# A change to a kernel

A Trainium2 kernel in raw Bass. Each change is traced through the code before it is run; then its result is given, and at the end why.

## The inputs

The reference program's inputs, by name, type and shape:

~~~text
x: float32 [8, 128, 512]
itok_B_2_6: int32 [8]
itok_B_0_2: int32 [8]
L0_cond_W_gate: float32 [1376, 512]
L0_cond_W_up: float32 [1376, 512]
L0_cond_W_down: float32 [512, 1376]
L0_cond_A_gate: float32 [1, 16, 16, 512]
L0_cond_B_gate: float32 [1, 16, 1376, 16]
L0_cond_A_up: float32 [1, 16, 16, 512]
L0_cond_B_up: float32 [1, 16, 1376, 16]
L0_cond_A_down: float32 [1, 16, 16, 1376]
L0_cond_B_down: float32 [1, 16, 512, 16]
L1_cond_W: float32 [512, 512]
L1_cond_lora_A: float32 [5, 512, 32]
L1_cond_lora_B_w: float32 [512, 32]
~~~

## The kernel

This version passes the check below. Lines that stand in the diff are not repeated here, as marked.

~~~python
from contextlib import ExitStack
import concourse.bass as bass
from concourse import mybir
F32 = mybir.dt.float32
F32R = mybir.dt.float32r
I32 = mybir.dt.int32
ALU = mybir.AluOpType
ACT = mybir.ActivationFunctionType
P = 128
SEQS = 8
TOK = SEQS * P
HALF = 512
HALVES = TOK // HALF
PER_HALF = HALF // P
H = 512
HC = H // P
F = 1376
FC = -(-F // P)
# ... lines 19 to 33 stand in the diff
            return ctx.enter_context(nc.sbuf_tensor(name, shape, dt))
        def sem(name):
            return ctx.enter_context(nc.semaphore(name))
        x_hi = sb("x_hi", [P, HC, TOK], F32R)
        x_lo = sb("x_lo", [P, HC, TOK], F32R)
        x_full = sb("x_full", [P, HC, TOK], F32)
        act_hi = sb("act_hi", [P, FC, TOK], F32R)
        act_lo = sb("act_lo", [P, FC, TOK], F32R)
# ... lines 42 to 62 stand in the diff
        b_one_stack = a_late[0:STACK, 2 * A1:2 * A1 + H]
        b_down_raw = b_raw[0:STACK, :, :].rearrange("p a (b c) -> p (a b) c", c=H)
# ... lines 65 to 76 stand in the diff
        b_loaded = [sem(f"b_loaded{s}") for s in range(2)]
        b_down_loaded = sem("b_down_loaded")
        b_one_loaded = sem("b_one_loaded")
        idx_step = sem("idx_step")
# ... lines 81 to 86 stand in the diff
        down_lo_ready = sem("down_lo_ready")
        one_hi_ready = sem("one_hi_ready")
        one_lo_ready = sem("one_lo_ready")
        a_gu_hi_ready = sem("a_gu_hi_ready")
        a_gu_lo_ready = sem("a_gu_lo_ready")
        a_down_hi_ready = sem("a_down_hi_ready")
        a_down_lo_ready = sem("a_down_lo_ready")
        a_one_hi_ready = sem("a_one_hi_ready")
        a_one_lo_ready = sem("a_one_lo_ready")
        b_hi_ready = sem("b_hi_ready")
        b_ready = sem("b_ready")
        b_down_hi_ready = sem("b_down_hi_ready")
        b_down_ready = sem("b_down_ready")
        b_one_hi_ready = sem("b_one_hi_ready")
        b_one_ready = sem("b_one_ready")
# ... lines 102 to 107 stand in the diff
        silu_done = sem("silu_done")
        mult_done = sem("mult_done")
        act_hi_ready = sem("act_hi_ready")
        act_lo_ready = sem("act_lo_ready")
        down_step_done = sem("down_step_done")
        down_done = sem("down_done")
        x1_ready = sem("x1_ready")
        x1_hi_ready = sem("x1_hi_ready")
        x1_lo_ready = sem("x1_lo_ready")
        out_done = sem("out_done")
# ... lines 118 to 123 stand in the diff
            return psum[:, 4 * s + 2:4 * s + 4, :]
        @block.sync
        def _(sp):
            def load_gate_up(f, slot):
# ... lines 128 to 134 stand in the diff
                sp.dma_start(w_raw[:, 1, slot * H:(slot + 1) * H],
# ... lines 136 to 161 stand in the diff
                sp.wait_ge(b_ready, f - 1)
                load_b(f, slot, seq)
            with sp.Fori(1, PAIRS) as pair:
                load_step(2 * pair, 0)
                load_step(2 * pair + 1, 1)
            load_step(FC - 1, 0)
            for f in range(2):
                if f == 0:
                    sp.wait_ge(w_lo_ready, PIECES + FC - 2)
                load_down(f, f)
            sp.wait_ge(w_lo_ready, PIECES + FC - 1)
            load_one(0, 0, 0)
# ... lines 174 to 180 stand in the diff
                load_down(f, f % 2)
            label = [sp.value_load(idx[0:1, 1, b:b + 1], min_val=0, max_val=LABELERS - 1) for b in range(SEQS)]
            sp.wait_ge(b_down_ready, 1)
            for b in range(SEQS):
                sp.dma_start(a_one_raw[:, b * P:(b + 1) * P],
                             a_one[bass.ds(label[b], 1), :, :].rearrange("i p n -> (i p) n")).then_inc(a_one_loaded, 16)
            sp.dma_start(b_one_raw, b_one).then_inc(b_one_loaded, 16)
            with sp.Fori(2, PAIRS) as pair:
                for s in range(2):
                    sp.wait_ge(down_lo_ready, 2 * pair + s - 1)
                    load_down(2 * pair + s, s)
            sp.wait_ge(down_lo_ready, FC - 2)
            load_down(FC - 1, 0)
            sp.wait_ge(down_lo_ready, FC - 1)
# ... lines 195 to 212 stand in the diff
            b_lo(FC - 1, 0)
            pool.wait_ge(b_down_hi_ready, 1)
# ... lines 215 to 222 stand in the diff
                                        ALU.add).then_inc(x_full_ready, 1)
            pool.wait_ge(x_full_ready, HC)
# ... lines 225 to 235 stand in the diff
            piece = 2 * H // PIECES
            def hi_of_weights(loads, f, slot):
                act.wait_ge(w_loaded[slot], loads)
                nc.scalar.copy(w_hi[:, slot, :], w_raw[:, slot, :]).then_inc(w_hi_ready, 1)
            def hi_of_b(pair, slot):
                act.wait_ge(b_loaded[slot], 16 * SEQS * (pair + 1))
# ... lines 242 to 253 stand in the diff
                nc.scalar.activation(silu, gate_banks(s).rearrange("p n c -> p (n c)"), ACT.Silu).then_inc(silu_done, 1)
            def hi_of_act(f, s):
# ... lines 256 to 277 stand in the diff
                act.wait_ge(gate_up_done, f)
                hi_of_weights(16 * (pair_of_next + (1 if s == 0 else 0)), f + 1, 1 - s)
                hi_of_b(pair_of_next, 1 - s)
                act.wait_ge(mult_done, f)
                activate(f, s)
                hi_of_act(f, s)
            with act.Fori(0, PAIRS - 1) as pair:
                step(2 * pair + 1, 1, pair + 1)
                step(2 * pair + 2, 0, pair + 1)
            step(FC - 2, 1, PAIRS)
            def hi_of_down(f, loads, slot):
                act.wait_ge(down_loaded[slot], loads)
                cols = slice(slot * H, (slot + 1) * H)
                nc.scalar.copy(w_hi[:, 1, cols], w_raw[:, 1, cols]).then_inc(down_hi_ready, 1)
            def hi_of_one(k, slot, half):
                act.wait_ge(one_loaded[k], 16)
                cols = slice(half * H, (half + 1) * H)
                nc.scalar.copy(w_hi[:, slot, cols], w_raw[:, slot, cols]).then_inc(one_hi_ready, 1)
            act.wait_ge(gate_up_done, FC - 1)
            hi_of_down(0, 16, 0)
            hi_of_down(1, 16, 1)
            act.wait_ge(mult_done, FC - 1)
            activate(FC - 1, 0)
            hi_of_act(FC - 1, 0)
            act.wait_ge(gate_up_done, FC)
            act.wait_ge(b_down_loaded, 16 * SEQS)
# ... lines 304 to 310 stand in the diff
                    hi_of_down(2 * pair + s, 16 * (pair + 1), s)
            act.wait_ge(down_step_done, FC - 2)
            hi_of_down(FC - 1, 16 * (PAIRS + 1), 0)
            act.wait_ge(a_one_loaded, 16 * SEQS)
            nc.scalar.copy(a_one_hi.rearrange("p k (b c) -> p k b c", b=SEQS),
                           a_one_raw.rearrange("p (b k c) -> p k b c", b=SEQS, k=HC)).then_inc(a_one_hi_ready, 1)
            act.wait_ge(b_one_loaded, 16)
            nc.scalar.copy(b_one_stack, b_one_raw).then_inc(b_one_hi_ready, 1)
            act.wait_ge(down_step_done, FC - 1)
            hi_of_one(2, 1, 1)
            for c in range(HC):
                act.wait_ge(x1_ready, c + 1)
# ... lines 323 to 329 stand in the diff
            def lo(out, raw, hi, ready):
                nc.vector.tensor_tensor(out, raw, hi.bitcast(F32), ALU.subtract).then_inc(ready, 1)
# ... lines 332 to 343 stand in the diff
                up = up_banks(s).rearrange("p n c -> p (n c)")
                nc.vector.tensor_tensor(up, silu, up, ALU.mult).then_inc(mult_done, 1)
            def lo_of_act(f, s):
                dve.wait_ge(act_hi_ready, f + 1)
                at = bass.ds(f, 1)
                nc.vector.tensor_tensor(act_lo[:, at, :].rearrange("p a n -> p (a n)"),
# ... lines 350 to 379 stand in the diff
                lo_of_weights(f + 1, 1 - s)
                multiply(f, s)
                lo_of_act(f, s)
            with dve.Fori(0, PAIRS - 1) as pair:
                step(2 * pair + 1, 1)
                step(2 * pair + 2, 0)
            step(FC - 2, 1)
            def lo_of_down(f, slot):
                dve.wait_ge(down_hi_ready, f + 1)
                cols = slice(slot * H, (slot + 1) * H)
                lo(w_lo[:, 1, cols], w_raw[:, 1, cols], w_hi[:, 1, cols], down_lo_ready)
            def lo_of_one(k, slot, half):
                dve.wait_ge(one_hi_ready, k + 1)
                cols = slice(half * H, (half + 1) * H)
                lo(w_lo[:, slot, cols], w_raw[:, slot, cols], w_hi[:, slot, cols], one_lo_ready)
            lo_of_down(0, 0)
            lo_of_down(1, 1)
            multiply(FC - 1, 0)
# ... lines 398 to 404 stand in the diff
            lo_of_down(FC - 1, 0)
            dve.wait_ge(a_one_hi_ready, 1)
# ... lines 407 to 427 stand in the diff
                (w_h, w_l), (v_h, v_l) = w_parts, v_parts
                for w, v in ((w_h, v_h), (w_h, v_l), (w_l, v_h)):
                    for n in range(HALVES):
# ... lines 431 to 490 stand in the diff
                    pe.wait_ge(act_lo_ready, FC)
# ... lines 492 to 498 stand in the diff
            def banks(c):
                return psum[:, bank_of(c):bank_of(c) + 2, :]
            def down_chunk(f, slot, c, first=False):
                cols = slice(slot * H + c * P, slot * H + (c + 1) * P)
                at = bass.ds(f, 1)
                return product(banks(c), (w_hi[:, 1, cols], w_lo[:, 1, cols]),
                               (act_hi[:, at, :].rearrange("p a n -> p (a n)"), act_lo[:, at, :].rearrange("p a n -> p (a n)")), first)
            def down_step(f, slot, first=False):
                pe.wait_ge(down_hi_ready, f + 1)
# ... lines 508 to 515 stand in the diff
            down_step(1, 1)
            with pe.Fori(1, PAIRS) as pair:
                down_step(2 * pair, 0)
# ... lines 519 to 529 stand in the diff
                cols = slice(half * H + o * P, half * H + (o + 1) * P)
                product(banks(o), (w_hi[:, slot, cols], w_lo[:, slot, cols]), (x_hi[:, k, :], x_lo[:, k, :]), k == 0)
            pe.wait_ge(a_one_hi_ready, 1)
            pe.wait_ge(a_one_lo_ready, 1)
            for k in range(HC):
                pe.wait_ge(one_hi_ready, k + 1)
                pe.wait_ge(one_lo_ready, k + 1)
# ... lines 537 to 543 stand in the diff
                    one_chunk(k, o)
# ... lines 545 to 562 stand in the diff
    import concourse.bacc as bacc
    from concourse.bass_utils import run_bass_kernel_spmd
    def padded(a, axis):
        pad = [(0, 0)] * a.ndim
        pad[axis] = (0, FP - F)
        return np.pad(a, pad)
    gate_up = np.stack([padded(np.asarray(w), 0).reshape(FC, P, HC, P) for w in (L0_cond_W_gate, L0_cond_W_up)])
    gate_up = gate_up.transpose(1, 4, 3, 0, 2).reshape(FC, P, 2 * H)
    down = padded(np.asarray(L0_cond_W_down), 1).T.reshape(FC, P, H)
    one = np.asarray(L1_cond_W).T
    a_gate_up = np.concatenate([np.asarray(L0_cond_A_gate)[0], np.asarray(L0_cond_A_up)[0]], 1)
    a_gate_up = a_gate_up.reshape(ADAPTERS, GROUP, HC, P).transpose(0, 3, 2, 1).reshape(ADAPTERS, P, HC * GROUP)
# ... lines 575 to 593 stand in the diff
    host = {name: np.ascontiguousarray(a) for name, a in host.items()}
    aps = [nc.dram_tensor(name, a.shape, mybir.dt.from_np(a.dtype), kind="ExternalInput").ap() for name, a in host.items()]
    out_t = nc.dram_tensor("out_t", (H, TOK), F32, kind="ExternalOutput").ap()
    gated_lora_mlp_then_lora_linear(nc, *aps, out_t)
    result = run_bass_kernel_spmd(nc, [host], core_ids=[0])
    return result.results[0]["out_t"].T.reshape(SEQS, P, H)
~~~

## The check

Each version is built for the chip and then run in the instruction-level simulator with its race detector on. The run must end, and the outputs must be finite and agree with the reference within bounds. A version can fail by a data race, a semaphore race, a deadlock, NaN or inf, wrong values, a read of memory that it has not written, or a refusal by the build. The simulator fills memory that was never written with NaN and refuses most reads of bytes that still belong to an earlier tile.

## Change 1, to the kernel above

~~~diff
--- before.py
+++ after.py
@@ -19,15 +19,19 @@
 FP = FC * P
 RANK = 16
 GROUP = 32
+PAIR = 2 * P
+PAIRS_OF_SEQS = SEQS // 2
 STACK = 3 * GROUP
 ADAPTERS = 16
 LABELERS = 5
 LORA_SCALE = 0.5
+X_PIECES = HC + 1
 PIECES = HC
 PAIRS = (FC - 1) // 2
+WARM_UP = 8
 def bank_of(c):
     return (6 + 2 * c) % 8
-def gated_lora_mlp_then_lora_linear(nc, x_t, adapter, labeler, w_gate_up, w_down, w_one, a_gate_up, a_down, a_one,
+def gated_lora_mlp_then_lora_linear(nc, x_t, adapter, labeler, own, w_gate_up, w_down, w_one, a_gate_up, a_down, a_one,
                                     b_gate_up, b_down, b_one, out_t):
     with ExitStack() as ctx:
         def sb(name, shape, dt):
@@ -42,21 +46,25 @@
         w_raw = sb("w_raw", [P, 2, 2 * H], F32)
         w_hi = sb("w_hi", [P, 2, 2 * H], F32R)
         w_lo = sb("w_lo", [P, 2, 2 * H], F32R)
-        b_raw = sb("b_raw", [P, 2, SEQS * 2 * P], F32)
-        b_stack = sb("b_stack", [STACK, 2, SEQS * 2 * P], F32R)
+        b_raw = sb("b_raw", [P, 2, PAIRS_OF_SEQS * 2 * P], F32)
+        b_stack = sb("b_stack", [STACK, 2, PAIRS_OF_SEQS * 2 * P], F32R)
         a_late = sb("a_late", [P, FC * SEQS * GROUP], F32R)
-        t_stack = sb("t_stack", [STACK, TOK], F32R)
+        t_full = [sb(f"t_full{g}", [GROUP, TOK], F32) for g in range(2)]
+        t_stacks = [sb(f"t_stack{g}", [STACK, TOK], F32R) for g in range(2)]
+        t_stack = t_stacks[0]
+        own_sb = sb("own_sb", [GROUP, HALVES, PAIR], F32)
+        warm = sb("warm", [P, HALF], mybir.dt.bfloat16)
         idx_raw = sb("idx_raw", [1, 2, SEQS], I32)
         idx_wrap = sb("idx_wrap", [1, 2, SEQS], I32)
         idx_sum = sb("idx_sum", [1, 2, SEQS], I32)
         idx = sb("idx", [1, 2, SEQS], I32)
         psum = ctx.enter_context(nc.psum_tensor("psum", [P, 8, HALF], F32))
         silu = x_full[:, HC - 1, :]
-        a_gu_raw = x_full[:, 0, :]
+        a_gu_raw = b_raw[:, 1, :]
         a_down_raw = x_full[:, 1:3, :].rearrange("p a b -> p (a b)")[:, 0:SEQS * FC * RANK]
         a_gu_hi = act_hi[:, FC - 1, :].rearrange("p (k c) -> p k c", k=HC)
         a_gu_lo = act_lo[:, FC - 1, :].rearrange("p (k c) -> p k c", k=HC)
-        a_down_hl = a_late[:, :].rearrange("p (f b c) -> p f b c", f=FC, b=SEQS)
+        a_down_hl = a_late[:, :].rearrange("p (f c) -> p f c", f=FC)
         A1 = HC * SEQS * GROUP
         a_one_hi = a_late[:, 0:A1].rearrange("p (k c) -> p k c", k=HC)
         a_one_lo = a_late[:, A1:2 * A1].rearrange("p (k c) -> p k c", k=HC)
@@ -65,12 +73,15 @@
         b_down_stack = b_stack[:, :, :].rearrange("p a (b c) -> p (a b) c", c=H)
         a_one_raw = b_raw[:, 0, 0:A1]
         b_one_raw = b_raw[0:STACK, 1, 0:H]
-        x_loaded = [sem(f"x_loaded{k}") for k in range(HC)]
+        x_loaded = [sem(f"x_loaded{i}") for i in range(X_PIECES)]
         w0_loaded = [sem(f"w0_loaded{k}") for k in range(HC)]
         w_loaded = [sem(f"w_loaded{s}") for s in range(2)]
         down_loaded = [sem(f"down_loaded{s}") for s in range(2)]
         one_loaded = [sem(f"one_loaded{k}") for k in range(HC)]
         idx_loaded = sem("idx_loaded")
+        own_loaded = sem("own_loaded")
+        warm_set = sem("warm_set")
+        warm_done = sem("warm_done")
         a_gu_loaded = sem("a_gu_loaded")
         a_down_loaded = sem("a_down_loaded")
         a_one_loaded = sem("a_one_loaded")
@@ -81,6 +92,7 @@
         x_hi_ready = sem("x_hi_ready")
         x_lo_ready = sem("x_lo_ready")
         x_full_ready = sem("x_full_ready")
+        t_full_ready = sem("t_full_ready")
         w_hi_ready = sem("w_hi_ready")
         w_lo_ready = sem("w_lo_ready")
         down_hi_ready = sem("down_hi_ready")
@@ -102,6 +114,9 @@
         t_done = sem("t_done")
         t_hi_ready = sem("t_hi_ready")
         t_again_ready = sem("t_again_ready")
+        t_down_left = sem("t_down_left")
+        t_one_hi_ready = sem("t_one_hi_ready")
+        t_one_lo_ready = sem("t_one_lo_ready")
         t_lo_ready = sem("t_lo_ready")
         gate_done = sem("gate_done")
         gate_up_done = sem("gate_up_done")
@@ -118,6 +133,9 @@
         out_ready = sem("out_ready")
         stored = sem("stored")
         block = ctx.enter_context(nc.Block())
+        x_pieces = [[slice(0, HALF), slice(HALF, TOK)]] + [[slice(0, TOK)]] * (HC - 1)
+        out_pieces = [(o, slice(n * HALF, (n + 1) * HALF)) for o in range(HC) for n in range(HALVES)]
+        out_pieces[-1:] = [(HC - 1, slice(TOK - HALF, TOK - PAIR)), (HC - 1, slice(TOK - PAIR, TOK))]
         def gate_banks(s):
             return psum[:, 4 * s:4 * s + 2, :]
         def up_banks(s):
@@ -128,7 +146,7 @@
                 sp.dma_start(w_raw[:, slot, :], w_gate_up[bass.ds(f, 1), :, :].rearrange("a p n -> (a p) n")).then_inc(w_loaded[slot], 16)
             def load_b(f, slot, seq):
                 for b in range(SEQS):
-                    sp.dma_start(b_raw[0:STACK, slot, b * 2 * P:(b + 1) * 2 * P],
+                    sp.dma_start(b_raw[b % 2:STACK:2, slot, b // 2 * 2 * P:(b // 2 + 1) * 2 * P],
                                  b_gate_up[bass.ds(seq[b], 1), bass.ds(f, 1), :, :].rearrange("i f p n -> (i f p) n")
                                  ).then_inc(b_loaded[slot], 16)
             def load_down(f, slot):
@@ -136,26 +154,27 @@
                              w_down[bass.ds(f, 1), :, :].rearrange("a p n -> (a p) n")).then_inc(down_loaded[slot], 16)
             def load_one(k, slot, half):
                 sp.dma_start(w_raw[:, slot, half * H:(half + 1) * H], w_one[k * P:(k + 1) * P, :]).then_inc(one_loaded[k], 16)
-            sp.dma_start(idx_raw[:, 0, :], adapter).then_inc(idx_loaded, 16)
-            sp.dma_start(idx_raw[:, 1, :], labeler).then_inc(idx_loaded, 16)
             piece = 2 * H // PIECES
+            i = 0
             for k in range(HC):
                 sp.dma_start(w_raw[:, 0, k * piece:(k + 1) * piece],
                              w_gate_up[0, :, k * piece:(k + 1) * piece]).then_inc(w0_loaded[k], 16)
-                sp.dma_start(x_full[:, k, :], x_t[k * P:(k + 1) * P, :]).then_inc(x_loaded[k], 16)
+                for tok in x_pieces[k]:
+                    sp.dma_start(x_full[:, k, tok], x_t[k * P:(k + 1) * P, tok]).then_inc(x_loaded[i], 16)
+                    i += 1
             sp.wait_ge(idx_step, 3)
             seq = [sp.value_load(idx[0:1, 0, b:b + 1], min_val=0, max_val=ADAPTERS - 1) for b in range(SEQS)]
-            sp.wait_ge(x_lo_ready, 1)
             for b in range(SEQS):
                 sp.dma_start(a_gu_raw[:, b * P:(b + 1) * P],
                              a_gate_up[bass.ds(seq[b], 1), :, :].rearrange("i p n -> (i p) n")).then_inc(a_gu_loaded, 16)
+            load_gate_up(1, 1)
             load_b(0, 0, seq)
-            load_gate_up(1, 1)
-            load_b(1, 1, seq)
-            sp.wait_ge(x_lo_ready, 3)
+            sp.wait_ge(x_lo_ready, X_PIECES - 1)
             for b in range(SEQS):
                 sp.dma_start(a_down_raw[:, b * FC * RANK:(b + 1) * FC * RANK],
                              a_down[bass.ds(seq[b], 1), :, :].rearrange("i p n -> (i p) n")).then_inc(a_down_loaded, 16)
+            sp.wait_ge(a_gu_lo_ready, 4)
+            load_b(1, 1, seq)
             def load_step(f, slot):
                 sp.wait_ge(w_lo_ready, f + PIECES - 2)
                 load_gate_up(f, slot)
@@ -174,7 +193,7 @@
             load_one(1, 0, 1)
             sp.wait_ge(b_ready, FC)
             for b in range(SEQS):
-                sp.dma_start(b_down_raw[:, b, :],
+                sp.dma_start(b_down_raw[b % 2:STACK:2, b // 2, :],
                              b_down[bass.ds(seq[b], 1), :, :].rearrange("i p n -> (i p) n")).then_inc(b_down_loaded, 16)
             for f in (2, 3):
                 sp.wait_ge(down_lo_ready, f - 1)
@@ -195,18 +214,21 @@
             load_one(2, 1, 1)
             sp.wait_ge(down_lo_ready, FC)
             load_one(3, 1, 0)
-            for o in range(HC):
-                for n in range(HALVES):
-                    sp.wait_ge(out_ready, HALVES * o + n + 1)
-                    sp.dma_start(out_t[o * P:(o + 1) * P, n * HALF:(n + 1) * HALF],
-                                 x_full[:, o, n * HALF:(n + 1) * HALF]).then_inc(stored, 16)
-            sp.wait_ge(stored, 16 * HC * HALVES)
+            for i, (o, tok) in enumerate(out_pieces):
+                sp.wait_ge(out_ready, i + 1)
+                sp.dma_start(out_t[o * P:(o + 1) * P, tok], x_full[:, o, tok]).then_inc(stored, 16)
+            sp.wait_ge(stored, 16 * len(out_pieces))
         @block.gpsimd
         def _(pool):
             def b_lo(f, slot):
                 pool.wait_ge(b_hi_ready, f + 1)
                 last = b_stack[2 * GROUP:STACK, slot, :]
                 nc.gpsimd.tensor_tensor(last, b_raw[2 * GROUP:STACK, slot, :], last.bitcast(F32), ALU.subtract).then_inc(b_ready, 1)
+            nc.gpsimd.memset(warm[:, :], 1.0).then_inc(warm_set, 1)
+            pool.dma_start(idx_raw[:, 0, :], adapter).then_inc(idx_loaded, 16)
+            pool.dma_start(idx_raw[:, 1, :], labeler).then_inc(idx_loaded, 16)
+            pool.dma_start(own_sb[:, :, :].rearrange("p n c -> p (n c)"), own).then_inc(own_loaded, 16)
+            pool.wait_ge(warm_set, 1)
             with pool.Fori(0, PAIRS) as pair:
                 b_lo(2 * pair, 0)
                 b_lo(2 * pair + 1, 1)
@@ -215,8 +237,7 @@
             last = b_down_stack[2 * GROUP:STACK, :, :]
             nc.gpsimd.tensor_tensor(last, b_down_raw[2 * GROUP:STACK, :, :], last.bitcast(F32), ALU.subtract).then_inc(b_down_ready, 1)
             pool.wait_ge(b_down_ready, 1)
-            pool.wait_ge(a_gu_lo_ready, 1)
-            pool.wait_ge(a_down_lo_ready, 1)
+            pool.wait_ge(a_down_lo_ready, 2)
             pool.wait_ge(mult_done, FC)
             for k in range(HC):
                 nc.gpsimd.tensor_tensor(x_full[:, k, :], x_hi[:, k, :].bitcast(F32), x_lo[:, k, :].bitcast(F32),
@@ -225,11 +246,21 @@
             pool.wait_ge(b_one_hi_ready, 1)
             last = b_one_stack[2 * GROUP:STACK, :]
             nc.gpsimd.tensor_tensor(last, b_one_raw[2 * GROUP:STACK, :], last.bitcast(F32), ALU.subtract).then_inc(b_one_ready, 1)
-        def sequences_of_quadrant(banks, j):
-            return banks[GROUP * j:GROUP * (j + 1), :, j * P:(j + 1) * P]
         def in_stack(part, j):
             rows = t_stack[GROUP * part:GROUP * (part + 1), :].rearrange("p (n c) -> p n c", n=HALVES)
             return rows[:, :, j * P:(j + 1) * P]
+        def t_of_sequences(j):
+            return t_banks[GROUP * j:GROUP * (j + 1), :, j * P:(j + 1) * P]
+        def t_of_pairs(q):
+            return t_banks[GROUP * q:GROUP * (q + 1), :, q // 2 * PAIR:(q // 2 + 1) * PAIR]
+        def a_gu_columns(part, g, s):
+            return part.rearrange("p k (q g r s) -> p k q g r s", g=2, r=RANK, s=2)[:, :, :, g, :, s]
+        def a_gu_loaded_columns(g, s):
+            return a_gu_raw.rearrange("p (q s k g r) -> p k q s g r", s=2, k=HC, g=2, r=RANK)[:, :, :, s, g, :]
+        def a_down_loaded_columns(s):
+            return a_down_raw.rearrange("p (q s f r) -> p f q s r", s=2, f=FC, r=RANK)[:, :, :, s, :]
+        def a_down_parts(ap_of_columns, part, s):
+            return ap_of_columns.rearrange("p f (q h r s) -> p f q h r s", h=2, r=RANK, s=2)[:, :, :, part, :, s]
         t_banks = psum[:, bank_of(HC - 1):bank_of(HC - 1) + 2, :]
         @block.scalar
         def _(act):
@@ -242,12 +273,16 @@
                 nc.scalar.copy(b_stack[:, slot, :], b_raw[0:STACK, slot, :]).then_inc(b_hi_ready, 1)
             def hi_of_tile(hi, raw, ready):
                 nc.scalar.copy(hi, raw).then_inc(ready, 1)
-            def hi_of_t(use):
-                act.wait_ge(t_done, use + 1)
+            def hi_of_t(use, g):
+                act.wait_ge(t_full_ready, use + 1)
+                nc.scalar.copy(t_stacks[g][0:GROUP, :], t_full[g][:, :]).then_inc(t_hi_ready, 1)
+                nc.scalar.copy(t_stacks[g][2 * GROUP:STACK, :], t_full[g][:, :]).then_inc(t_again_ready, 1)
+            def hi_of_last_t():
+                act.wait_ge(t_done, 3)
                 for j in range(PER_HALF):
-                    nc.scalar.activation(in_stack(0, j), sequences_of_quadrant(t_banks, j), ACT.Copy,
-                                         scale=LORA_SCALE).then_inc(t_hi_ready, 1)
-                act.wait_ge(t_hi_ready, PER_HALF * (use + 1))
+                    nc.scalar.activation(in_stack(0, j), t_of_sequences(j), ACT.Copy,
+                                         scale=LORA_SCALE).then_inc(t_one_hi_ready, 1)
+                act.wait_ge(t_one_hi_ready, PER_HALF)
                 nc.scalar.copy(t_stack[2 * GROUP:STACK, :], t_stack[0:GROUP, :].bitcast(F32)).then_inc(t_again_ready, 1)
             def activate(f, s):
                 act.wait_ge(gate_done, f + 1)
@@ -256,22 +291,27 @@
                 act.wait_ge(mult_done, f + 1)
                 nc.scalar.copy(act_hi[:, bass.ds(f, 1), :].rearrange("p a n -> p (a n)"),
                                up_banks(s).rearrange("p n c -> p (n c)")).then_inc(act_hi_ready, 1)
+            i = 0
             for k in range(HC):
                 act.wait_ge(w0_loaded[k], 16)
                 cols = slice(k * piece, (k + 1) * piece)
                 nc.scalar.copy(w_hi[:, 0, cols], w_raw[:, 0, cols]).then_inc(w_hi_ready, 1)
-                act.wait_ge(x_loaded[k], 16)
-                nc.scalar.copy(x_hi[:, k, :], x_full[:, k, :]).then_inc(x_hi_ready, 1)
+                for tok in x_pieces[k]:
+                    act.wait_ge(x_loaded[i], 16)
+                    nc.scalar.copy(x_hi[:, k, tok], x_full[:, k, tok]).then_inc(x_hi_ready, 1)
+                    i += 1
             act.wait_ge(a_gu_loaded, 16 * SEQS)
-            nc.scalar.copy(a_gu_hi.rearrange("p k (b c) -> p k b c", b=SEQS),
-                           a_gu_raw.rearrange("p (b k c) -> p k b c", b=SEQS, k=HC)).then_inc(a_gu_hi_ready, 1)
+            for g in range(2):
+                for s in range(2):
+                    nc.scalar.copy(a_gu_columns(a_gu_hi, g, s), a_gu_loaded_columns(g, s)).then_inc(a_gu_hi_ready, 1)
+            hi_of_weights(16, 1, 1)
             hi_of_b(0, 0)
-            hi_of_weights(16, 1, 1)
-            hi_of_t(0)
+            act.wait_ge(a_down_loaded, 16 * SEQS)
+            for s in range(2):
+                nc.scalar.copy(a_down_parts(a_down_hl, 0, s), a_down_loaded_columns(s)).then_inc(a_down_hi_ready, 1)
             hi_of_b(0, 1)
-            act.wait_ge(a_down_loaded, 16 * SEQS)
-            nc.scalar.copy(a_down_hl[:, :, :, 0:RANK],
-                           a_down_raw.rearrange("p (b f c) -> p f b c", b=SEQS, f=FC)).then_inc(a_down_hi_ready, 1)
+            hi_of_t(0, 0)
+            hi_of_t(1, 1)
             activate(0, 0)
             hi_of_act(0, 0)
             def step(f, s, pair_of_next):
@@ -304,7 +344,7 @@
             nc.scalar.copy(b_down_stack, b_down_raw).then_inc(b_down_hi_ready, 1)
             hi_of_one(0, 0, 0)
             hi_of_one(1, 0, 1)
-            hi_of_t(1)
+            hi_of_t(2, 0)
             with act.Fori(1, PAIRS) as pair:
                 for s in range(2):
                     act.wait_ge(down_step_done, 2 * pair + s - 1)
@@ -323,7 +363,7 @@
                 nc.scalar.copy(x_hi[:, c, :], x_full[:, c, :]).then_inc(x1_hi_ready, 1)
             act.wait_ge(down_done, HC)
             hi_of_one(3, 1, 0)
-            hi_of_t(2)
+            hi_of_last_t()
         @block.vector
         def _(dve):
             piece = 2 * H // PIECES
@@ -332,12 +372,18 @@
             def lo_of_weights(f, slot):
                 dve.wait_ge(w_hi_ready, f + PIECES)
                 lo(w_lo[:, slot, :], w_raw[:, slot, :], w_hi[:, slot, :], w_lo_ready)
-            def lo_of_t(use):
+            def t_of_group(out, q):
+                half_pairs = out.rearrange("p (n c) -> p n c", n=HALVES)[:, :, q // 2 * PAIR:(q // 2 + 1) * PAIR]
+                return nc.vector.scalar_tensor_tensor(half_pairs, t_of_pairs(q), LORA_SCALE, own_sb[:, :, :], ALU.mult, ALU.mult)
+            def lo_of_t(use, g):
+                dve.wait_ge(t_hi_ready, use + 1)
+                lo(t_stacks[g][GROUP:2 * GROUP, :], t_full[g][:, :], t_stacks[g][0:GROUP, :], t_lo_ready)
+            def lo_of_last_t():
                 for j in range(PER_HALF):
-                    dve.wait_ge(t_hi_ready, PER_HALF * use + j + 1)
-                    nc.vector.scalar_tensor_tensor(in_stack(1, j), sequences_of_quadrant(t_banks, j), LORA_SCALE,
+                    dve.wait_ge(t_one_hi_ready, j + 1)
+                    nc.vector.scalar_tensor_tensor(in_stack(1, j), t_of_sequences(j), LORA_SCALE,
                                                    in_stack(0, j).bitcast(F32), ALU.mult, ALU.subtract
-                                                   ).then_inc(t_lo_ready, 1)
+                                                   ).then_inc(t_one_lo_ready, 1)
             def multiply(f, s):
                 dve.wait_ge(silu_done, f + 1)
                 dve.wait_ge(gate_up_done, f + 1)
@@ -350,30 +396,43 @@
                                         up_banks(s).rearrange("p n c -> p (n c)"),
                                         act_hi[:, at, :].rearrange("p a n -> p (a n)").bitcast(F32),
                                         ALU.subtract).then_inc(act_lo_ready, 1)
-            dve.wait_ge(idx_loaded, 32)
-            for t, n in ((0, ADAPTERS), (1, LABELERS)):
-                last = nc.vector.tensor_scalar(idx_wrap[:, t, :], idx_raw[:, t, :], 0, n, ALU.is_lt, ALU.mult)
-            last.then_inc(idx_step, 1)
-            dve.wait_ge(idx_step, 1)
-            nc.vector.tensor_tensor(idx_sum[:, :, :], idx_raw[:, :, :], idx_wrap[:, :, :], ALU.add).then_inc(idx_step, 1)
-            dve.wait_ge(idx_step, 2)
-            for t, n in ((0, ADAPTERS), (1, LABELERS)):
-                last = nc.vector.tensor_scalar(idx[:, t, :], idx_sum[:, t, :], 0, n - 1, ALU.max, ALU.min)
-            last.then_inc(idx_step, 1)
+            def wrap_indices():
+                dve.wait_ge(idx_loaded, 32)
+                for t, n in ((0, ADAPTERS), (1, LABELERS)):
+                    last = nc.vector.tensor_scalar(idx_wrap[:, t, :], idx_raw[:, t, :], 0, n, ALU.is_lt, ALU.mult)
+                last.then_inc(idx_step, 1)
+                dve.wait_ge(idx_step, 1)
+                nc.vector.tensor_tensor(idx_sum[:, :, :], idx_raw[:, :, :], idx_wrap[:, :, :], ALU.add).then_inc(idx_step, 1)
+                dve.wait_ge(idx_step, 2)
+                for t, n in ((0, ADAPTERS), (1, LABELERS)):
+                    last = nc.vector.tensor_scalar(idx[:, t, :], idx_sum[:, t, :], 0, n - 1, ALU.max, ALU.min)
+                last.then_inc(idx_step, 1)
+            i = 0
             for k in range(HC):
                 dve.wait_ge(w_hi_ready, k + 1)
                 cols = slice(k * piece, (k + 1) * piece)
                 lo(w_lo[:, 0, cols], w_raw[:, 0, cols], w_hi[:, 0, cols], w_lo_ready)
-                dve.wait_ge(x_hi_ready, k + 1)
-                lo(x_lo[:, k, :], x_full[:, k, :], x_hi[:, k, :], x_lo_ready)
-            dve.wait_ge(a_gu_hi_ready, 1)
-            lo(a_gu_lo.rearrange("p k (b c) -> p k b c", b=SEQS), a_gu_raw.rearrange("p (b k c) -> p k b c", b=SEQS, k=HC),
-               a_gu_hi.rearrange("p k (b c) -> p k b c", b=SEQS), a_gu_lo_ready)
+                for tok in x_pieces[k]:
+                    dve.wait_ge(x_hi_ready, i + 1)
+                    lo(x_lo[:, k, tok], x_full[:, k, tok], x_hi[:, k, tok], x_lo_ready)
+                    i += 1
+                if k == 0:
+                    wrap_indices()
+            for g in range(2):
+                for s in range(2):
+                    dve.wait_ge(a_gu_hi_ready, 2 * g + s + 1)
+                    lo(a_gu_columns(a_gu_lo, g, s), a_gu_loaded_columns(g, s), a_gu_columns(a_gu_hi, g, s), a_gu_lo_ready)
             lo_of_weights(1, 1)
-            lo_of_t(0)
-            dve.wait_ge(a_down_hi_ready, 1)
-            lo(a_down_hl[:, :, :, RANK:GROUP], a_down_raw.rearrange("p (b f c) -> p f b c", b=SEQS, f=FC),
-               a_down_hl[:, :, :, 0:RANK], a_down_lo_ready)
+            for s in range(2):
+                dve.wait_ge(a_down_hi_ready, s + 1)
+                lo(a_down_parts(a_down_hl, 1, s), a_down_loaded_columns(s), a_down_parts(a_down_hl, 0, s), a_down_lo_ready)
+            dve.wait_ge(own_loaded, 16)
+            dve.wait_ge(t_done, 1)
+            for g in range(2):
+                t_of_group(t_full[g], g)
+                t_of_group(t_full[g], 2 + g).then_inc(t_full_ready, 1)
+            lo_of_t(0, 0)
+            lo_of_t(1, 1)
             multiply(0, 0)
             lo_of_act(0, 0)
             def step(f, s):
@@ -398,7 +457,13 @@
             lo_of_act(FC - 1, 0)
             lo_of_one(0, 0, 0)
             lo_of_one(1, 0, 1)
-            lo_of_t(1)
+            dve.wait_ge(t_done, 2)
+            for q in range(2 * HALVES):
+                last = t_of_group(t_full[q % 2], q)
+            last.then_inc(t_down_left, 1)
+            dve.wait_ge(t_down_left, 1)
+            nc.vector.tensor_tensor(t_full[0][:, :], t_full[0][:, :], t_full[1][:, :], ALU.add).then_inc(t_full_ready, 1)
+            lo_of_t(2, 0)
             with dve.Fori(1, PAIRS) as pair:
                 lo_of_down(2 * pair, 0)
                 lo_of_down(2 * pair + 1, 1)
@@ -407,21 +472,25 @@
             lo(a_one_lo.rearrange("p k (b c) -> p k b c", b=SEQS), a_one_raw.rearrange("p (b k c) -> p k b c", b=SEQS, k=HC),
                a_one_hi.rearrange("p k (b c) -> p k b c", b=SEQS), a_one_lo_ready)
             lo_of_one(2, 1, 1)
-            for c in range(HC):
+            def add_x(c):
                 dve.wait_ge(down_done, c + 1)
                 dve.wait_ge(x_full_ready, c + 1)
                 at = psum[:, bank_of(c):bank_of(c) + 2, :].rearrange("p n c -> p (n c)")
                 nc.vector.tensor_tensor(x_full[:, c, :], at, x_full[:, c, :], ALU.add).then_inc(x1_ready, 1)
+            def lo_of_x1(c):
                 dve.wait_ge(x1_hi_ready, c + 1)
                 lo(x_lo[:, c, :], x_full[:, c, :], x_hi[:, c, :], x1_lo_ready)
+            add_x(0)
+            for c in range(1, HC):
+                add_x(c)
+                lo_of_x1(c - 1)
+            lo_of_x1(HC - 1)
             lo_of_one(3, 1, 0)
-            lo_of_t(2)
-            for o in range(HC):
-                dve.wait_ge(out_done, o + 1)
-                for n in range(HALVES):
-                    cols = slice(n * HALF, (n + 1) * HALF)
-                    nc.vector.tensor_tensor(x_full[:, o, cols], psum[:, bank_of(o) + n, :], x_full[:, o, cols],
-                                            ALU.add).then_inc(out_ready, 1)
+            lo_of_last_t()
+            for i, (o, tok) in enumerate(out_pieces):
+                dve.wait_ge(out_done, HALVES * o + tok.start // HALF + 1)
+                at = psum[:, bank_of(o) + tok.start // HALF, tok.start % HALF:(tok.stop - 1) % HALF + 1]
+                nc.vector.tensor_tensor(x_full[:, o, tok], at, x_full[:, o, tok], ALU.add).then_inc(out_ready, 1)
         @block.tensor
         def _(pe):
             def product(out, w_parts, v_parts, first):
@@ -431,60 +500,79 @@
                         mm = nc.tensor.matmul(out[:, n, :], w, v[:, n * HALF:(n + 1) * HALF],
                                               start=first and w is w_h and v is v_h, stop=False)
                 return mm
-            def t_product(a_h, a_l, v_h, v_l, k, first, last):
+            def t_product(out, a_h, a_l, v_h, v_l, k, first, last):
                 for n in range(HALVES):
                     cols = slice(n * P, (n + 1) * P)
                     tok = slice(n * HALF, (n + 1) * HALF)
                     for w, v in ((a_h, v_h), (a_h, v_l), (a_l, v_h)):
-                        mm = nc.tensor.matmul(t_banks[:, n, :], w[:, k, cols], v[:, k, tok],
+                        mm = nc.tensor.matmul(out[:, n, :], w[:, k, cols], v[:, k, tok],
                                               start=first and w is a_h and v is v_h, stop=last and w is a_l)
                 return mm
-            def adapters(out, stack_of):
-                for b in range(SEQS):
-                    n, j = divmod(b, PER_HALF)
-                    mm = nc.tensor.matmul(out[:, n, j * P:(j + 1) * P], stack_of(b), t_stack[:, b * P:(b + 1) * P],
-                                          start=False, stop=j == PER_HALF - 1)
+            def adapters(out, stack_of, t):
+                for q in range(PAIRS_OF_SEQS):
+                    n, j = divmod(q, 2)
+                    mm = nc.tensor.matmul(out[:, n, j * PAIR:(j + 1) * PAIR], stack_of(q), t[:, q * PAIR:(q + 1) * PAIR],
+                                          start=False, stop=j == 1)
                 return mm
-            def gate_up_chunk(k, s):
-                for g, out in enumerate((gate_banks(s), up_banks(s))):
+            def gate_up_chunk(k, s, which=(0, 1)):
+                for g in which:
+                    out = (gate_banks(s), up_banks(s))[g]
                     cols = slice((2 * k + g) * P, (2 * k + g + 1) * P)
                     product(out, (w_hi[:, s, cols], w_lo[:, s, cols]), (x_hi[:, k, :], x_lo[:, k, :]), k == 0)
             def gate_up_adapters(f, s):
                 pe.wait_ge(b_ready, f + 1)
                 for g, (out, done) in enumerate(((gate_banks(s), gate_done), (up_banks(s), gate_up_done))):
-                    adapters(out, lambda b, g=g: b_stack[:, s, (2 * b + g) * P:(2 * b + g + 1) * P]).then_inc(done, 1)
-            def step(f, s, reused=True):
+                    adapters(out, lambda q: b_stack[:, s, (2 * q + g) * P:(2 * q + g + 1) * P], t_stacks[g]).then_inc(done, 1)
+            def step(f, s):
                 pe.wait_ge(w_hi_ready, f + PIECES)
                 pe.wait_ge(w_lo_ready, f + PIECES)
-                if reused:
-                    pe.wait_ge(silu_done, f - 1)
-                    pe.wait_ge(act_lo_ready, f - 1)
+                pe.wait_ge(silu_done, f - 1)
+                pe.wait_ge(act_lo_ready, f - 1)
                 for k in range(HC):
                     gate_up_chunk(k, s)
                 gate_up_adapters(f, s)
-            for k in range(HC):
-                if k == HC - 1:
-                    pe.wait_ge(x_hi_ready, HC)
-                    pe.wait_ge(x_lo_ready, HC)
-                    pe.wait_ge(a_gu_hi_ready, 1)
-                    pe.wait_ge(a_gu_lo_ready, 1)
-                    for kk in range(HC):
-                        mm = t_product(a_gu_hi, a_gu_lo, x_hi, x_lo, kk, kk == 0, kk == HC - 1)
-                    mm.then_inc(t_done, 1)
+            pe.wait_ge(warm_set, 1)
+            for i in range(WARM_UP):
+                mm = nc.tensor.matmul(psum[:, 7, :], warm[:, 0:P], warm[:, :], start=True, stop=True)
+            mm.then_inc(warm_done, 1)
+            pe.wait_ge(w_hi_ready, 1)
+            for n, tok in enumerate(x_pieces[0]):
+                pe.wait_ge(x_hi_ready, n + 1)
+                for w, v in ((w_hi, x_hi), (w_lo, x_hi), (w_hi, x_lo)):
+                    if n == 0 and w is w_lo:
+                        pe.wait_ge(w_lo_ready, 1)
+                    if v is x_lo:
+                        pe.wait_ge(x_lo_ready, n + 1)
+                    for g, out in enumerate((gate_banks(0), up_banks(0))):
+                        nc.tensor.matmul(out[:, n, :], w[:, 0, g * P:(g + 1) * P], v[:, 0, tok],
+                                         start=w is w_hi and v is x_hi, stop=False)
+            for k in range(1, HC):
                 pe.wait_ge(w_hi_ready, k + 1)
                 pe.wait_ge(w_lo_ready, k + 1)
-                pe.wait_ge(x_hi_ready, k + 1)
-                pe.wait_ge(x_lo_ready, k + 1)
+                pe.wait_ge(x_hi_ready, k + 2)
+                pe.wait_ge(x_lo_ready, k + 2)
                 gate_up_chunk(k, 0)
-            pe.wait_ge(t_again_ready, 1)
-            pe.wait_ge(t_lo_ready, PER_HALF)
+            pe.wait_ge(a_gu_hi_ready, 4)
+            pe.wait_ge(a_gu_lo_ready, 4)
+            pe.wait_ge(warm_done, 1)
+            for k in range(HC):
+                mm = t_product(up_banks(1), a_gu_hi, a_gu_lo, x_hi, x_lo, k, k == 0, k == HC - 1)
+            mm.then_inc(t_done, 1)
+            pe.wait_ge(w_hi_ready, 1 + PIECES)
+            pe.wait_ge(w_lo_ready, 1 + PIECES)
+            for k in range(HC):
+                gate_up_chunk(k, 1, which=(0,))
+            pe.wait_ge(t_again_ready, 2)
+            pe.wait_ge(t_lo_ready, 2)
             gate_up_adapters(0, 0)
-            step(1, 1, reused=False)
+            for k in range(HC):
+                gate_up_chunk(k, 1, which=(1,))
+            gate_up_adapters(1, 1)
             with pe.Fori(1, PAIRS) as pair:
                 step(2 * pair, 0)
                 step(2 * pair + 1, 1)
             step(FC - 1, 0)
-            pe.wait_ge(a_down_lo_ready, 1)
+            pe.wait_ge(a_down_lo_ready, 2)
             pe.wait_ge(act_lo_ready, FC - 1)
             for f in range(FC):
                 if f == FC - 1:
@@ -492,7 +580,7 @@
                 for n in range(HALVES):
                     for v in (act_hi, act_lo):
                         mm = nc.tensor.matmul(t_banks[:, n, :],
-                                              a_down_hl[:, f, n * PER_HALF:(n + 1) * PER_HALF, :].rearrange("p b c -> p (b c)"),
+                                              a_down_hl[:, f, n * P:(n + 1) * P],
                                               v[:, f, n * HALF:(n + 1) * HALF],
                                               start=f == 0 and v is act_hi, stop=f == FC - 1 and v is act_lo)
             mm.then_inc(t_done, 1)
@@ -508,8 +596,7 @@
                 pe.wait_ge(down_lo_ready, f + 1)
                 for c in range(HC):
                     if first and c == HC - 1:
-                        pe.wait_ge(t_hi_ready, 2 * PER_HALF)
-                        pe.wait_ge(t_lo_ready, 2 * PER_HALF)
+                        pe.wait_ge(t_down_left, 1)
                     mm = down_chunk(f, slot, c, first)
                 mm.then_inc(down_step_done, 1)
             down_step(0, 0, first=True)
@@ -519,11 +606,12 @@
                 down_step(2 * pair + 1, 1)
             pe.wait_ge(down_hi_ready, FC)
             pe.wait_ge(down_lo_ready, FC)
-            pe.wait_ge(t_again_ready, 2)
+            pe.wait_ge(t_again_ready, 3)
+            pe.wait_ge(t_lo_ready, 3)
             pe.wait_ge(b_down_ready, 1)
             for c in range(HC):
                 down_chunk(FC - 1, 0, c)
-                adapters(banks(c), lambda b: b_down_stack[:, b, c * P:(c + 1) * P]).then_inc(down_done, 1)
+                adapters(banks(c), lambda q: b_down_stack[:, q, c * P:(c + 1) * P], t_stack).then_inc(down_done, 1)
             place = [(0, 0), (0, 1), (1, 1), (1, 0)]
             def one_chunk(k, o):
                 slot, half = place[k]
@@ -537,7 +625,7 @@
                 pe.wait_ge(x1_hi_ready, k + 1)
                 pe.wait_ge(x1_lo_ready, k + 1)
                 if k == HC - 1:
-                    t_product(a_one_hi, a_one_lo, x_hi, x_lo, k, False, True).then_inc(t_done, 1)
+                    t_product(t_banks, a_one_hi, a_one_lo, x_hi, x_lo, k, False, True).then_inc(t_done, 1)
                 for o in range(HC - 1):
                     if k == 0:
                         pe.wait_ge(x1_ready, o + 1)
@@ -545,18 +633,22 @@
                 if k == 0:
                     pe.wait_ge(x1_ready, HC)
                 if k < HC - 1:
-                    t_product(a_one_hi, a_one_lo, x_hi, x_lo, k, k == 0, False)
+                    t_product(t_banks, a_one_hi, a_one_lo, x_hi, x_lo, k, k == 0, False)
             pe.wait_ge(b_one_ready, 1)
-            pe.wait_ge(t_lo_ready, 3 * PER_HALF)
-            pe.wait_ge(t_again_ready, 3)
+            pe.wait_ge(t_one_lo_ready, PER_HALF)
+            pe.wait_ge(t_again_ready, 4)
             for o in range(HC):
-                if o == HC - 1:
-                    for k in range(HC):
-                        one_chunk(k, o)
                 for n in range(HALVES):
-                    mm = nc.tensor.matmul(banks(o)[:, n, :], b_one_stack[:, o * P:(o + 1) * P],
-                                          t_stack[:, n * HALF:(n + 1) * HALF], start=False, stop=True)
-                mm.then_inc(out_done, 1)
+                    tok = slice(n * HALF, (n + 1) * HALF)
+                    if o == HC - 1:
+                        for k in range(HC):
+                            slot, half = place[k]
+                            cols = slice(half * H + o * P, half * H + (o + 1) * P)
+                            for w, v in ((w_hi, x_hi), (w_hi, x_lo), (w_lo, x_hi)):
+                                nc.tensor.matmul(banks(o)[:, n, :], w[:, slot, cols], v[:, k, tok],
+                                                 start=k == 0 and w is w_hi and v is x_hi, stop=False)
+                    nc.tensor.matmul(banks(o)[:, n, :], b_one_stack[:, o * P:(o + 1) * P], t_stack[:, tok],
+                                     start=False, stop=True).then_inc(out_done, 1)
 def kernel(x, itok_B_2_6, itok_B_0_2, L0_cond_W_gate, L0_cond_W_up, L0_cond_W_down, L0_cond_A_gate, L0_cond_B_gate,
            L0_cond_A_up, L0_cond_B_up, L0_cond_A_down, L0_cond_B_down, L1_cond_W, L1_cond_lora_A, L1_cond_lora_B_w):
     import numpy as np
@@ -575,19 +667,17 @@
     a_down = padded(np.asarray(L0_cond_A_down)[0], 2).reshape(ADAPTERS, RANK, FC, P).transpose(0, 3, 2, 1)
     a_down = a_down.reshape(ADAPTERS, P, FC * RANK)
     a_one = np.asarray(L1_cond_lora_A).reshape(LABELERS, HC, P, GROUP).transpose(0, 2, 1, 3).reshape(LABELERS, P, HC * GROUP)
-    b_gate_up = np.zeros((ADAPTERS, FC, 3, 2, RANK, 2, P), np.float32)
-    for g, b in enumerate((L0_cond_B_gate, L0_cond_B_up)):
-        b = padded(np.asarray(b)[0], 1).reshape(ADAPTERS, FC, P, RANK).transpose(0, 1, 3, 2)
-        b_gate_up[:, :, :, g, :, g, :] = b[:, :, None]
-    b_gate_up = b_gate_up.reshape(ADAPTERS, FC, STACK, 2 * P)
-    b_down = np.tile(np.asarray(L0_cond_B_down)[0].transpose(0, 2, 1), (1, STACK // RANK, 1))
+    b_gate_up = np.stack([padded(np.asarray(b)[0], 1).reshape(ADAPTERS, FC, P, RANK) for b in (L0_cond_B_gate, L0_cond_B_up)])
+    b_gate_up = np.tile(b_gate_up.transpose(1, 2, 4, 0, 3).reshape(ADAPTERS, FC, RANK, 2 * P), (1, 1, 3, 1))
+    b_down = np.tile(np.asarray(L0_cond_B_down)[0].transpose(0, 2, 1), (1, 3, 1))
     b_one = np.tile(np.asarray(L1_cond_lora_B_w).T, (3, 1))
+    own = np.tile(np.repeat(np.eye(2, dtype=np.float32), P, axis=1), (RANK, HALVES))
     nc = bacc.Bacc("TRN2", target_bir_lowering=False, num_devices=1)
     host = {
         "x_t": np.asarray(x).reshape(TOK, H).T,
         "adapter": np.asarray(itok_B_2_6).reshape(1, SEQS),
         "labeler": np.asarray(itok_B_0_2).reshape(1, SEQS),
-        "w_gate_up": gate_up, "w_down": down, "w_one": one,
+        "own": own, "w_gate_up": gate_up, "w_down": down, "w_one": one,
         "a_gate_up": a_gate_up, "a_down": a_down, "a_one": a_one,
         "b_gate_up": b_gate_up, "b_down": b_down, "b_one": b_one,
     }
~~~

### Trace

1. Hunks, in order.
   - Constants: PAIR=256, PAIRS_OF_SEQS=4, X_PIECES=5, WARM_UP=8. New input `own`.
   - Buffers: `b_raw` and `b_stack` are halved. `t_full0/1`, a second `t_stack`, `own_sb` and `warm` are new. `a_gu_raw` moves to `b_raw[:, 1, :]`, and `a_down_hl` gets a flat column axis.
   - Semaphores: own, warm, `t_full_ready`, `t_down_left`, `t_one_*`.
   - SP: x chunk 0 comes in two pieces, B loads go to alternate partitions, loads are reordered, and the output comes in nine pieces.
   - Pool: memset of `warm`, index and own DMAs, changed waits.
   - Views: `t_of_sequences`, `t_of_pairs`, and column views of A.
   - ACT: four copies for A gate/up, two for A down, `hi_of_t(use, g)`.
   - DVE: `t_of_group`, `lo_of_t(use, g)`, reordered x1 work, output pieces.
   - PE: warm-up in bank 7, first T into `up_banks(1)`, gate chunks of step 1 before the adapters, last output by halves.
   - Host: B tiled to 48 rows, `own` built.

2. Space per partition. `b_raw` and `b_stack` go from 16384 to 8192 bytes each, saving 16384. Added: `t_full` 8192, the second `t_stack` 4096, `own_sb` 2048, `warm` 1024, which is 15360. The total shrinks by 1024 bytes.

3. Shapes of B. `b_raw[b % 2:STACK:2, ...]` names 48 partitions, and the host tiles 16 ranks three times to 48 rows. The partition step is in dim 0, where the Trainium skill says a DMA takes its partitions. Together, the loads for b=0 and b=1 fill partitions 0 to 95 of column block 0. For `b_down_raw`, 2*1024/512 gives 4 blocks, which matches `b // 2` from 0 to 3. All stack rows are written.

4. Does `a_gu_raw` collide with B slot 1? It is 1024 columns wide, equal to SEQS*P. `load_b(1, 1, seq)` follows `sp.wait_ge(a_gu_lo_ready, 4)`. Each lo subtract follows its ACT copy through `a_gu_hi_ready`, so both readers are finished. The A-down load into `x_full[:, 1:3]` waits for `x_lo_ready` at 4, which is two pieces of chunk 0 plus chunks 1 and 2. Both overlaps close.

5. T layout. Columns of A for one k are (q g r s) = 4*2*16*2 = 256. A half takes 128 of them, so the output partition is 64*(pair in half) + 32*g + 2*r + s. `t_of_group(t_full[g], g)` and `(..., 2 + g)` take quadrants g and 2+g with columns 0:256 and 256:512 of each half. `own` has row p equal to eye row p%2, repeated over 128 columns, so it masks the other sequence of the pair. The arithmetic is right if the source banks are right. The instruction has one PSUM tensor and one SBUF tensor as inputs, which is legal.

6. Source banks. `bank_of(3) = (6 + 6) % 8 = 4`, so `t_banks = psum[:, bank_of(HC - 1):bank_of(HC - 1) + 2, :]` is banks 4 and 5. The helper reads `t_banks[GROUP * q:GROUP * (q + 1), :, ...]`, so it reads banks 4 and 5 for every use.
   The first product is `t_product(up_banks(1), a_gu_hi, ...)`. `up_banks(s)` returns `psum[:, 4 * s + 2:4 * s + 4, :]`, which for s=1 is banks 6 and 7. Does anything in DVE redirect the first read to banks 6 and 7? `t_of_group(out, q)` takes only the destination and q, and calls `t_of_pairs(q)`. Nothing redirects it. The first T is written to banks 6 and 7 and read from banks 4 and 5.

7. Who owns banks 4 and 5 then? `gate_banks(1)` is `psum[:, 4:6, :]`. Directly after `mm.then_inc(t_done, 1)` PE waits for `w_hi_ready` and `w_lo_ready` at 1 + PIECES = 5. It then runs `gate_up_chunk(k, 1, which=(0,))` for k=0..3, which is 24 matmuls into banks 4 and 5 over all 128 partitions.
   DVE produces the fifth `w_lo_ready` in `lo_of_weights(1, 1)`, before its two A-down subtracts. It then waits for `own_loaded` at 16 and `t_done` at 1, and reads banks 4 and 5.

8. Is there an order between these matmuls and the DVE read? From PE to DVE, the only increment before the read is `t_done`, attached to the last T matmul, which precedes the gate chunks. From DVE to PE, `t_full_ready` goes to ACT, and its result reaches PE as `t_again_ready` 2 and `t_lo_ready` 2. PE waits for those only after the gate chunks. The `w_lo_ready` wait is met before the read. Neither direction orders the pair.
   The read and the writes touch the same bytes, in the same bank and quadrant. The Trainium skill's PSUM page says that TensorE writing and VectorE reading one bank and quadrant at once raises a collision error, and that the hardware does not arbitrate. This is a data race.

9. Could it show as something else first? No printed line writes banks 4 and 5 before this point: the warm-up uses `psum[:, 7, :]`, and chunk 0 and step 0 use banks 0 to 3. If the read ran before the matmuls it would meet unwritten memory. The likely timing is different. PE goes straight from `t_done` to the gate chunks, because its weights are ready before DVE handles A down, while DVE still has `a_down_loaded` and two subtracts behind it. The T values would also be wrong.

10. Is anything stopped before this point? The ACT order is x copies, A gate/up, weights 1, b 0, A down, b 1, then T. SP issues b 1 after `a_gu_lo_ready` 4, which DVE reaches from the ACT copies alone. PE gets `a_gu_hi_ready` 4 and `a_gu_lo_ready` 4. DVE runs `wrap_indices` after chunk 0 and depends only on Pool's DMAs, so SP's `idx_step` 3 comes. No cycle is found.
    The warm-up writes bank 7 with start=True and stop=True, and T starts banks 6 and 7 afresh on the same engine afterwards. Four free copies over [p k q r] stay within partition plus three dims.

11. Remaining places. The second T writes and reads `t_banks`. PE's chunk c=3 of `down_step(0, 0, first=True)` waits for `t_down_left` at 1, given after all four group reads, so that use is ordered. The last T uses `t_banks` and `t_of_sequences`, which agree. `t_again_ready` counts 2, 3, 4, and `t_lo_ready` counts 2, 3. `out_done` is eight increments; the last pieces (tok.start 512 and 768, o=3) both need 8. The output is sound.

12. Weighing. The bank mismatch of step 6 is certain on every schedule, and the unordered access of step 8 is its first visible form: DVE's `t_of_group` on banks 4 and 5 against PE's gate chunks for step 1. The forecast is a data race in PSUM. Less likely are a read of unwritten PSUM, or wrong values if the race went unnoticed.

Verdict before the run: it fails with a data race (chance of passing: 3 in 100).

### Result

The version failed with a data race.

~~~text
PsumBankConflict: PSUM bank conflict (core 0): DVE READ(psum) and the earlier PE WRITE(psum) both use PSUM bank 4, partitions 0-31, and nothing orders them: the earlier instruction is PE instruction #101 and engine DVE is only synchronized with PE instructions through #80.
Prior Instruction I-1220 :  PE Matmult out=[dt.float32@psum_set+2048:[[4096, 128], [1, 512]]] in=[dt.float32r@x_lo_set+3072:[[4096, 128], [1, 512]], dt.float32r@w_hi_set+1792:[[2048, 128], [1, 128]]] start_tensor_calc=False stop_tensor_calc=False tile_size=(128, 128) tile_position=(0, 0) 
Current Instruction I-932 : DVE TensorScalarPtr wait:S[t_done]>=1 out=[dt.float32@t_full0_set:[[1024, 32], [512, 2], [1, 256]]] in=[dt.float32@psum_set+2048:[[4096, 32], [512, 2], [1, 256]], 0.5, dt.float32@own_sb_set:[[512, 32], [1, 512]]] op0=AluOpType.mult reverse0=False op1=AluOpType.mult reverse1=False apply_transpose=False is_tensor_scalar_addr=False is_scalar_tensor_tensor=True is_tensor_tensor_scan=False negate_second_output=False 
~~~

## Trying a fix

Steps 6 to 8 found it: I-932 is `t_of_group` reading bank 4 through `t_banks`, and I-1220, PE #101, is a gate chunk of step 1. PE #80 carries `t_done`. The first read has to name `up_banks(1)`, where its product lies.

~~~diff
--- before.py
+++ after.py
@@ -252,6 +252,6 @@
         def t_of_sequences(j):
             return t_banks[GROUP * j:GROUP * (j + 1), :, j * P:(j + 1) * P]
-        def t_of_pairs(q):
-            return t_banks[GROUP * q:GROUP * (q + 1), :, q // 2 * PAIR:(q // 2 + 1) * PAIR]
+        def t_of_pairs(banks, q):
+            return banks[GROUP * q:GROUP * (q + 1), :, q // 2 * PAIR:(q // 2 + 1) * PAIR]
         def a_gu_columns(part, g, s):
             return part.rearrange("p k (q g r s) -> p k q g r s", g=2, r=RANK, s=2)[:, :, :, g, :, s]
@@ -373,7 +373,7 @@
                 dve.wait_ge(w_hi_ready, f + PIECES)
                 lo(w_lo[:, slot, :], w_raw[:, slot, :], w_hi[:, slot, :], w_lo_ready)
-            def t_of_group(out, q):
+            def t_of_group(out, banks, q):
                 half_pairs = out.rearrange("p (n c) -> p n c", n=HALVES)[:, :, q // 2 * PAIR:(q // 2 + 1) * PAIR]
-                return nc.vector.scalar_tensor_tensor(half_pairs, t_of_pairs(q), LORA_SCALE, own_sb[:, :, :], ALU.mult, ALU.mult)
+                return nc.vector.scalar_tensor_tensor(half_pairs, t_of_pairs(banks, q), LORA_SCALE, own_sb[:, :, :], ALU.mult, ALU.mult)
             def lo_of_t(use, g):
                 dve.wait_ge(t_hi_ready, use + 1)
@@ -430,6 +430,6 @@
             dve.wait_ge(t_done, 1)
             for g in range(2):
-                t_of_group(t_full[g], g)
-                t_of_group(t_full[g], 2 + g).then_inc(t_full_ready, 1)
+                t_of_group(t_full[g], up_banks(1), g)
+                t_of_group(t_full[g], up_banks(1), 2 + g).then_inc(t_full_ready, 1)
             lo_of_t(0, 0)
             lo_of_t(1, 1)
@@ -460,5 +460,5 @@
             dve.wait_ge(t_done, 2)
             for q in range(2 * HALVES):
-                last = t_of_group(t_full[q % 2], q)
+                last = t_of_group(t_full[q % 2], t_banks, q)
             last.then_inc(t_down_left, 1)
             dve.wait_ge(t_down_left, 1)
~~~

The first read now meets banks 6 and 7 after `t_done`, while the gate chunks write banks 4 and 5. The up chunks return to banks 6 and 7 only after `t_again_ready` 2 and `t_lo_ready` 2, which follow all four reads. The second T keeps `t_banks`. No count or space changes. What remains is a later fault that the race hid, in the reordered tail or the left-out lines; a pass is likely. Chance of passing: 88 in 100.

The patched version passed the check.

The pass confirms that the first T read and step 1's gate matmuls no longer meet and that the outputs agree within bounds; the patched version was not run on a chip. The patch cures the fault and adds no wait, so no overlap or part of the change is given up. No other printed place needs it: `t_of_sequences` serves the last T, which `t_banks` holds. The hunks were tested only together.

## Why change 1 failed

Two engines' accesses to one PSUM bank and quadrant need an order, and a read must name the banks that its product wrote. The first half comes from the message and the Trainium skill's PSUM page, and the second follows from the code. Before the change the first T was written and read through `t_banks`, and PE waited for `t_again_ready` and `t_lo_ready` before `step(1, 1, reused=False)`.

A chip would be harmed: by the code the first T's values are wrong, and by that page a collision error can be raised (not run).

The trace in hindsight. The forecast was right. Steps 6 to 8 decided it, and the message confirms the bank and the pair. Step 9 is loose in "DVE still has `a_down_loaded`": ACT waits on that semaphore, while DVE waits for `a_down_hi_ready` at 1 and 2. Its timing was a guess, and the failing run settles only that the PE write came earlier in that run. The patched version's pass supports steps 10 and 11: no deadlock, and sound later T uses and output counts. The wrong T values named as a second effect are gone in it, as its outputs agree with the reference within bounds.

To carry over. When a change moves one use of a shared PSUM accumulator to other banks, compute the bank numbers at the writer and at every reader helper for that use, and check that whatever next writes the banks that a reader names is ordered after that read.
